# Normalised state-space layer followed by a thresholded mixture of experts

A Trainium2 kernel in raw Bass, and a series of changes to it. Each change is traced through the code, then its result is given.

For each of 16 batches the Activation engine normalises the rows, TensorE transposes and projects them, the Vector engine runs the state scan, and the normalised and base rows go to DRAM. The sync queue brings the sixteen expert weight units in, most of them through four slots of `ring`, and they are split into high and low fp16 parts under scales taken from their absolute sums or, for the last four, their largest absolute values. `zero_row(e)` forms expert e's output for a zero input, without `b2`, in a region of `zero_out`; `zero_rows` copies these regions into `g_bc`, and `add_zero_row` adds them into `c_bc`. The Activation engine then searches thresholds digit by digit, after which 39 tiles of 256 gathered rows pass through the experts, with GpSimd gathering, TensorE multiplying, the Activation engine applying Gelu, and the Vector engine splitting and draining. PSUM tensors change roles between phases, and every handover between engines is ordered by hand-counted semaphores.

## The inputs

The reference program's inputs, by name, type and shape:

~~~text
L0_attn_u: float32 [16, 512, 256]
L0_attn_log_lambda: float32 [64]
L0_attn_B_w: float32 [64, 256]
L0_attn_C_w: float32 [256, 64]
L0_attn_D: float32 [256]
L0_ffn_waff: float32 [8, 256]
L0_ffn_W1: float32 [8, 256, 1024]
L0_ffn_b1: float32 [8, 1024]
L0_ffn_W2: float32 [8, 1024, 256]
L0_ffn_b2: float32 [8, 256]
L0_ffn_affinity_threshold: float32 []
~~~

## The kernel

This version passes the check below. Parts that the changes do not touch are left out, as marked.

~~~python
import concourse.bass as bass
from concourse import mybir
from contextlib import ExitStack
F32 = mybir.dt.float32
F16 = mybir.dt.float16
I32 = mybir.dt.int32
ACT = mybir.ActivationFunctionType
ALU = mybir.AluOpType
AX = mybir.AxisListType
P = 128
def moe_ssm_kernel(nc, u, log_lambda, B_w, C_w, D_w, waff, W1, b1, W2, b2, threshold, out, xn_dram, base_dram, num_dram):
    B, S, D = u.shape
    N = B_w.shape[0]
    E, _, F = W1.shape
    Q = S // P
    T = B * Q
    TE = T * E
    TOKENS = B * S
    K = D // P
    C = F // P
    W = 2 * P
    NT = TOKENS // W + E - 1
    NS = 2 * NT
    PAIRS = B // 2
    UW = K * F
    NE = N + E
    QD = Q * D
    assert N == 64 and B * E == P and K * F == C * D and PAIRS == E and NT % 2 == 1
    EPS = 1e-5
    XS = 2.0 ** 11
    NEAR = -(2.0 ** -25)
    UNITS = 2 * E
    LATE = 4
    EARLY = UNITS - LATE
    PEEL = 10
# ... lines 36 to 42 left out
    with ExitStack() as ctx:
        def sb(name, cols, dt=F32, rows=P):
            return ctx.enter_context(nc.sbuf_tensor(name, [rows, cols], dt))
        def sem(name):
            return ctx.enter_context(nc.semaphore(name))
        def part(t, off, n):
            return t[:, off:off + n]
        area = sb("area", 4 * E * UW // 2)
        ring = sb("ring", 4 * UW)
# ... lines 52 to 64 left out
        lam = sb("lam", 4)
        lam_c = lam[:, 3:4]
        small = sb("small", 96)
        bmax = sb("bmax", 2 * E)
        rstd = sb("rstd", T)
        exps = sb("exps", UNITS, I32)
        exp_h = sb("exp_h", E, I32)
        tmp_i = sb("tmp_i", 2 * E, I32)
        wnorm = sb("wnorm", E)
        thr_bc = sb("thr_bc", 1)
        wsum = sb("wsum", UNITS + 2)
        wmax = sb("wmax", UNITS)
        scale_w = sb("scale_w", UNITS)
        inv_in = sb("inv_in", E)
        h_scale = sb("h_scale", E)
# ... lines 80 to 92 left out
        def high(e, w, off, n):
            return area16[:, w * HALF16 + e * 2 * UW + off:w * HALF16 + e * 2 * UW + off + n]
        def low(e, w, off, n):
            return area16[:, w * HALF16 + e * 2 * UW + UW + off:w * HALF16 + e * 2 * UW + UW + off + n]
        def xn_(b):
            return part(area, b // 2 * 4 * QD + b % 2 * QD, QD)
        def xu_(b):
            return part(area, b // 2 * 4 * QD + 2 * QD + b % 2 * QD, QD)
        def xn_cols(i):
            return part(area, i * 4 * QD, 2 * QD)
        def xu_cols(i):
            return part(area, i * 4 * QD + 2 * QD, 2 * QD)
        TG = T // 4
        PLANE = TG * NS // 2
        lo16 = [part(area, (UNITS - 4) * UW + n * TG * P // 2, TG * P // 2).bitcast(F16).rearrange("p (l t) -> p l t", t=TG)
                for n in range(4)]
        plane_at = (UNITS - 2) * UW
        assert T * P // 2 <= 2 * UW and 3 * PLANE <= UW
        raw = [part(ring, n * UW, UW) for n in range(4)]
# ... lines 112 to 142 left out
        def raw_at(n):
            return {14: g_bc, 15: part(area, (UNITS - 1) * UW, UW)}.get(n, raw[n % 4])
        o = 3 * UW
        st_b = ring[0:N, o:o + D]
# ... lines 147 to 152 left out
        HW = C * W
# ... lines 154 to 158 left out
        og = [part(ring, 3 * HW + (2 + n) * 2 * D, 2 * D) for n in range(2)]
        bg = [part(work, n * 2 * D, 2 * D) for n in range(2)]
        xg = [part(work, 2 * QD + n * 2 * D, 2 * D) for n in range(2)]
        xhi, xlo = [[part(work, 3 * QD + (2 * m + n) * D, D).bitcast(F16).rearrange("p (k t) -> p k t", k=K)
                     for n in range(2)] for m in range(2)]
        def psum(name, cols):
            return ctx.enter_context(nc.psum_tensor(name, [P, cols], F32))
        ps_t = psum("ps_t", 2 * S)
        ps_bu0 = psum("ps_bu0", S)
        ps_bu1 = psum("ps_bu1", S)
        ps_y = psum("ps_y", QD)
        ps_num = psum("ps_num", TE)
        ps_g = psum("ps_g", TE)
        ps_bu = [ps_bu0, ps_bu1]
        AFF_AT = TE - 1
        ps_h = [ps_t[:, 0:512], ps_t[:, 512:1024], ps_y[:, 0:512], ps_y[:, 512:1024]]
        CQ = C // 4
        QW = CQ * W
        ps_x = [ps_num, ps_g]
        ps_o = ps_bu
        s = {n: sem(n) for n in (
            "p_early", "p_late", "consts", "pe_const", "dve_const", "act_const", "lam_exp",
            "x_in0", "x_in1", "x_in2", "x_in3", "x_in4", "x_in5", "x_in6", "x_in7", "x_in8",
            "w_in0", "w_in1", "w_in2", "w_in3", "w_late",
            "ve_ok", "std", "rstd_ok", "xn_ok", "xt_ok", "xt_out", "bu_ok", "scan_ok", "num_ok", "y_ok", "dx_ok", "base_ok",
            "xn_out0", "xn_out1", "xn_out2", "xn_out3", "xn_out4", "xn_out5", "xn_out6", "xn_out7",
            "base_out0", "base_out1", "base_out2", "base_out3", "base_out4", "base_out5", "base_out6", "base_out7",
            "wsum_ok", "bound_ok", "wscale_ok", "whi_ok", "wlo_ok", "g_pe", "g_out", "c_ok", "b1_ok",
            "irep_ok", "low_ok", "dve_chain", "r_pool", "bmax_ok", "bmax_out", "bmax_in", "bmax_used", "scales_ok",
            "xnorm_ok", "xroot_ok", "gelu_ok", "aff_ok", "affsum_ok", "rows_t", "aff_t", "rows_ok", "oh_ok", "counts_ok", "exp_ok",
            "search", "key_hi_ok", "hi_found", "key_lo_ok", "lo_found", "places_ok", "plane_used", "idx_ok",
            "kept_ok", "kept_t", "kept_read", "slots_ok", "kept_inv", "mask_ok",
            "gx0", "gx1", "gb0", "gb1", "sc0", "sc1", "ix", "ib", "gates", "cleared",
            "f_xt", "f_xhi", "f_xlo", "f_h", "f_gelu", "f_hhi", "f_hlo", "f_y", "f_yr", "f_ym", "f_o")}
        def zero_out(i):
            return [ps_t[:, S:S + 2 * D], ps_g[:, 0:2 * D], ps_bu0[:, 0:2 * D], ps_bu1[:, 0:2 * D]][i]
        block = ctx.enter_context(nc.Block())
        w_in = [s[f"w_in{n}"] for n in range(4)]
        base_out = [s[f"base_out{n}"] for n in range(8)]
        xn_out = [s[f"xn_out{n}"] for n in range(8)]
        def wait(eng, sm, v):
            if not (isinstance(v, int) and v <= 0):
                eng.wait_ge(sm, v)
        def every_q(x, q):
            return x.rearrange("n (p q) -> n q p", q=Q)[:, q, :]
        def unit(n):
            return n % E, n // E
        SUMS = (1, 2, 3, 4, 6, 7, 8, 9, 10, 11, 12, 14)
        HIGHS = (3, 4, 5, 6, 7, 8, 9, 11, 12, 13, 14, 15)
        def xn_free(eng, i):
            eng.wait_ge(xn_out[i], 16)
            eng.wait_ge(s["dx_ok"], 2 * (2 * i + 2))
            eng.wait_ge(s["xt_ok"], K * (2 * i + 2))
        def home_free(eng, n):
            if n >= EARLY:
                eng.wait_ge(s["kept_inv"], 1)
            if n % 2 == 1:
                eng.wait_ge(base_out[n // 2], 16)
            elif n < EARLY:
                xn_free(eng, n // 2)
        @block.sync
        def _(sp):
            def u_in(i):
                sp.dma_start(xu_cols(i).rearrange("p (b c) -> p b c", b=2), u_v[:, 2 * i:2 * i + 2, :]).then_inc(s[f"x_in{i + 1}"], 16)
            def raw_in(n):
                e, w = unit(n)
                if n == 14:
                    sp.wait_ge(s["wsum_ok"], EARLY)
                    sp.wait_ge(s["wscale_ok"], EARLY)
                elif n == 15:
                    sp.wait_ge(base_out[7], 16)
# ... lines 230 to 236 left out
            def xn_store(i):
                sp.wait_ge(s["xn_ok"], 2 * i + 2)
                sp.dma_start(xn_v[:, 2 * i:2 * i + 2, :], xn_cols(i).rearrange("p (b c) -> p b c", b=2)).then_inc(xn_out[i], 16)
            def base_store(i):
                sp.wait_ge(s["base_ok"], 2 * i + 2)
                sp.dma_start(base_v[:, 2 * i:2 * i + 2, :], xu_cols(i).rearrange("p (b c) -> p b c", b=2)).then_inc(base_out[i], 16)
# ... lines 243 to 289 left out
            sp.wait_ge(s["slots_ok"], 1)
            for n in range(EARLY, UNITS):
                if n > EARLY:
                    sp.wait_ge(s["wlo_ok"], n)
                sp.dma_start(raw_late.rearrange("p (c d) -> p c d", c=C), w2_v[unit(n)[0]]).then_inc(s["w_late"], 16)
        @block.gpsimd
        def _(pool):
            g = nc.gpsimd
            link_n = [0]
            def link(ins):
                link_n[0] += 1
                ins.then_inc(s["r_pool"], 1)
                pool.wait_ge(s["r_pool"], link_n[0])
# ... lines 303 to 318 left out
            def gate(before):
                wait(pool, s["gates"], before)
                g.tensor_tensor(cnt[:, 5:6], ones[:, 0:1], ones[:, 0:1], ALU.add).then_inc(s["gates"], 1)
# ... lines 322 to 341 left out
            def add_zero_row(e):
                pool.wait_ge(s["g_out"], e // 2 + 1)
                wait(pool, s["c_ok"], e)
                g.tensor_tensor(c_bc[:, :], c_bc[:, :], g_bc[:, e * D:(e + 1) * D], ALU.add).then_inc(s["c_ok"], 1)
# ... lines 346 to 354 left out
            def is_tile(j):
                return not isinstance(j, int) or 0 <= j < NT
            def rows_in(m, r, gate_no):
                wait(pool, s["f_xt"], m - 1)
# ... lines 359 to 362 left out
                for h in range(2):
                    g.indirect_dma_start(out=xg[r % 2][:, h * D:(h + 1) * D], out_offset=None, in_=xn_dram,
                                         in_offset=bass.IndirectOffsetOnAxis(
                                             ap=idx_x[:, 2 * r + h:2 * r + h + 1], axis=0),
                                         bounds_check=bound, oob_is_err=False).then_inc(gx[r % 2], 16)
                return gate_no + 2
            def out_and_base(t_out, t_base, ro, rb, gate_no):
                if is_tile(t_out):
# ... lines 371 to 382 left out
                if is_tile(t_base):
# ... lines 384 to 386 left out
                    for h in range(2):
                        g.indirect_dma_start(out=bg[rb % 2][:, h * D:(h + 1) * D], out_offset=None, in_=base_dram,
                                             in_offset=bass.IndirectOffsetOnAxis(
                                                 ap=idx_b[:, 2 * rb + h:2 * rb + h + 1], axis=0),
                                             bounds_check=bound, oob_is_err=False).then_inc(gb[rb % 2], 16)
                return gate_no
            def step(m, r, gate_no):
                if is_tile(m):
                    gate_no = rows_in(m, r, gate_no)
                return out_and_base(m - 5, m - 3, (r + 3) % 4, (r + 1) % 4, gate_no)
            gates = 0
            for m in range(3):
# ... lines 399 to 406 left out
            for m in range(3, 5):
                gates = step(m, m % 4, gates)
            for m in range(5, 8):
                gates = rows_in(m, m % 4, gates)
            for m in range(5, 8):
                gates = out_and_base(m - 5, m - 3, (m + 3) % 4, (m + 1) % 4, gates)
            with pool.Fori(2, NT // 4) as i:
                for r in range(4):
                    step(i * 4 + r, r, i * 16 + (gates - 32 + 4 * r))
            gates += 4 * (NT // 4 * 4 - 8)
            for m in range(NT // 4 * 4, NT + 5):
                gates = step(m, m % 4, gates)
            for p in range(2):
                pool.wait_ge(sc[p], 32 * ((NT + 1 - p) // 2))
        @block.scalar
        def _(act):
# ... lines 423 to 431 left out
            def deviation(i):
                cols = slice(2 * i * Q, (2 * i + 2) * Q)
                act.wait_ge(s["ve_ok"], i + 1)
                a.activation(rstd[:, cols], ve[:, cols], ACT.Sqrt).then_inc(s["std"], 1)
            def normal(b):
                act.wait_ge(s["rstd_ok"], b // 2 + 1)
                for q in range(Q):
                    t = b * Q + q
                    last = a.activation(xn_(b)[:, q * D:(q + 1) * D], xu_(b)[:, q * D:(q + 1) * D], ACT.Identity,
                                        scale=rstd[:, t:t + 1], bias=nmr[:, t:t + 1])
                last.then_inc(s["xn_ok"], 1)
            def turned(b):
                for k in range(K):
                    act.wait_ge(s["xt_ok"], K * b + k + 1)
                    wait(act, s["bu_ok"], b - 1)
                    a.copy(xnt[b % 2][:, k, :], ps_t[:, k * S:(k + 1) * S]).then_inc(s["xt_out"], 1)
            def weight_sum(n):
                act.wait_ge(w_in[n % 4], 16 * (n // 4 + 1))
                wait(act, s["wsum_ok"], n)
                a.activation(junk, raw_at(n), ACT.Abs, accum_out=wsum[:, n:n + 1]).then_inc(s["wsum_ok"], 1)
            def high_part(n, src):
                e, w = unit(n)
                act.wait_ge(s["wscale_ok"], min(n, EARLY) + 1)
                home_free(act, n)
                a.activation(high(e, w, 0, UW), src, ACT.Copy, scale=scale_w[:, n:n + 1]).then_inc(s["whi_ok"], 1)
            def zero_rows(i):
                act.wait_ge(s["g_pe"], E if i == 3 else E - 1)
                act.wait_ge(s["wsum_ok"], EARLY + 1)
                a.copy(g_bc[:, 2 * i * D:(2 * i + 2) * D], zero_out(i)).then_inc(s["g_out"], 1)
            deviation(0)
            normal(0)
            normal(1)
            turned(0)
            act.wait_ge(s["p_early"], 4 * 16)
            a.activation(lam[0:N, 1:2], lam[0:N, 0:1], ACT.Exp, scale=-1.0).then_inc(s["lam_exp"], 1)
            for b in range(B):
                if b % 2 == 0 and b // 2 + 1 < PAIRS:
                    deviation(b // 2 + 1)
                if b + 1 < B:
                    turned(b + 1)
                if b + 2 < B:
                    normal(b + 2)
                if b == 1:
                    act.wait_ge(s["b1_ok"], 1)
                    a.activation(small[:, 0:E], ps_g[:, 0:E], ACT.Sqrt).then_inc(s["act_const"], 1)
                    a.activation(gelu_b[:, :], b1t[:, :], ACT.Gelu).then_inc(s["gelu_ok"], 1)
                if b == 13:
                    act.wait_ge(s["xnorm_ok"], 1)
                    a.activation(sq0, xnorm, ACT.Sqrt).then_inc(s["xroot_ok"], 1)
                if b in HIGHS:
                    high_part(HIGHS.index(b), raw_at(HIGHS.index(b)))
                if b in SUMS:
                    weight_sum(SUMS.index(b))
            a.activation(small[:, 62:63], lam_c, ACT.Exp)
            act.wait_ge(s["aff_ok"], 1)
            a.activation(signs, aff, ACT.Copy, accum_out=small[:, 16:17]).then_inc(s["affsum_ok"], 1)
            act.wait_ge(s["rows_t"], 1)
            a.copy(a_rows, ps_t[:, 0:S]).then_inc(s["rows_ok"], 1)
            act.wait_ge(s["aff_t"], 1)
            a.activation(small[:, 20:21], ps_num[:, AFF_AT:AFF_AT + 1], ACT.Exp, scale=-1.0 / (TOKENS * E), bias=thr_bc[:, :]).then_inc(s["exp_ok"], 1)
            a.activation(small[:, 62:63], lam_c, ACT.Gelu)
            bias, total, above, shift = [search[:, n:n + 1] for n in range(4)]
            chain = [0]
            def then(ins):
                chain[0] += 1
                ins.then_inc(s["search"], 1)
                act.wait_ge(s["search"], chain[0])
            def find(keys, digits, found, between):
                for n in range(digits):
                    then(a.activation(signs, keys, ACT.Sign, bias=bias, accum_out=total))
                    then(a.activation(above, total, ACT.Sign, bias=shift))
                    last = a.activation(bias, above, ACT.Identity, scale=-(2.0 ** (digits - 2 - n)), bias=bias)
                    if n < digits - 1:
                        then(last)
                        if between:
                            between(n)
                last.then_inc(found, 1)
            def second_half(n):
                if n == 4:
                    for i in range(3):
                        zero_rows(i)
                if n == 5:
                    split_x(0, 0)
                    zero_rows(3)
            def split_x(j, p):
                act.wait_ge(s["f_xt"], j + 1)
                if not (isinstance(j, int) and j < 2):
                    act.wait_ge(s["f_h"], (j - 1) * 4)
                a.activation(xhi[p].rearrange("p k t -> p (k t)"), ps_x[p][:, 0:K * W], ACT.Copy,
                             scale=XS).then_inc(s["f_xhi"], 1)
            def hidden(j):
                e = act.value_load(tile_expert[0:1, bass.ds(j, 1)], min_val=0, max_val=E - 1)
                for qt in range(4):
                    act.wait_ge(s["f_h"], j * 4 + (1 + qt))
                    if not (isinstance(j, int) and j < 1):
                        act.wait_ge(s["f_hlo"], (j - 1) * 4 + (1 + qt))
                    for c in range(qt * CQ, (qt + 1) * CQ):
                        ins = a.activation(h32[:, c * W:(c + 1) * W], ps_h[qt][:, c % CQ * W:(c % CQ + 1) * W], ACT.Gelu,
                                           bias=b1t[:, bass.ds(e * C + c, 1)], scale=inv_in[:, bass.ds(e, 1)])
                    ins.then_inc(s["f_gelu"], 1)
            def step(j, p):
                if isinstance(j, int) and j in (3, 4):
                    hidden(j)
                    split_x(j + 1, 1 - p)
                else:
                    split_x(j + 1, 1 - p)
                    hidden(j)
                if isinstance(j, int) and 4 <= j < 4 + LATE:
                    act.wait_ge(s["w_late"], 16 * (j - 3))
                    high_part(EARLY + j - 4, raw_late)
            act.wait_ge(s["key_hi_ok"], 1)
            find(key_hi, 14, s["hi_found"], None)
            act.wait_ge(s["key_lo_ok"], 1)
            find(key_hi, 16, s["lo_found"], second_half)
            act.wait_ge(s["wsum_ok"], UNITS)
            act.wait_ge(s["scales_ok"], 1)
            for j in range(PEEL):
                step(j, j % 2)
            with act.Fori(PEEL // 2, NT // 2) as i:
                for p in range(2):
                    step(i * 2 + p, p)
            hidden(NT - 1)
        @block.tensor
        def _(pe):
            t = nc.tensor
            pe.wait_ge(s["consts"], 1)
            def turn(b):
                pe.wait_ge(s["xn_ok"], b + 1)
                for k in range(K):
                    wait(pe, s["xt_out"], K * (b - 1) + k + 1)
                    for q in range(Q):
                        last = t.transpose(every_q(ps_t[:, k * S:(k + 1) * S], q),
                                           xn_(b)[:, q * D + k * P:q * D + (k + 1) * P], ident[:])
                    last.then_inc(s["xt_ok"], 1)
            turn(0)
            pe.wait_ge(s["p_early"], 4 * 16)
            for k in range(K):
                t.transpose(ps_bu1[:, k * N:(k + 1) * N], st_b[:, k * P:(k + 1) * P], ident[0:N, 0:N])
            for k in range(K):
                t.transpose(ps_bu1[0:N, 128 + k * P:128 + (k + 1) * P], st_c[:, k, :], ident[:])
            for k in range(K):
                last = t.transpose(ps_bu1[:, 384 + k * E:384 + (k + 1) * E], st_w[:, k * P:(k + 1) * P], ident[0:E, 0:E])
            last.then_inc(s["pe_const"], 1)
            def states_in(b):
                pe.wait_ge(s["xt_out"], K * (b + 1))
                wait(pe, s["scan_ok"], b - 1)
                for k in range(K):
                    last = t.matmul(ps_bu[b % 2][0:NE, :], bwk[:, k, :], xnt[b % 2][:, k, :], start=(k == 0), stop=(k == K - 1))
                last.then_inc(s["bu_ok"], 1)
            def routed(b):
                pe.wait_ge(s["scan_ok"], b + 1)
                for q in range(Q):
                    last = t.transpose(ps_num[:, q * P + b * E:q * P + (b + 1) * E], every_q(hs[b % 2][N:NE, :], q),
                                       ident[N:NE, N:NE])
                last.then_inc(s["num_ok"], 1)
            def states_out(b):
                pe.wait_ge(s["scan_ok"], b + 1)
                wait(pe, s["base_ok"], b)
                for q in range(Q):
                    last = t.matmul(ps_y[:, q * D:(q + 1) * D], every_q(hs[b % 2][0:N, :], q), ct[0:N, :],
                                    start=True, stop=True)
                last.then_inc(s["y_ok"], 1)
            def constants():
                pe.wait_ge(s["p_late"], 4 * 16)
                t.matmul(ps_g[:, 128:128 + D], ones[0:E, :], st_b2, start=True, stop=True)
                t.transpose(ps_g[:, 384:384 + E * C], st_b1, ident[0:E * C, 0:E * C])
                for k in range(K):
                    last = t.matmul(ps_g[:, 0:E], ones[:], watsq[:, k * E:(k + 1) * E], start=(k == 0), stop=(k == K - 1))
                last.then_inc(s["pe_const"], 1)
            def bound(n, dst):
                return t.matmul(dst, wsum[:, n:n + 1].to_broadcast([P, P]), ident[:], start=True, stop=True)
            pe.wait_ge(s["dve_const"], 1)
            for b in range(B):
                if b + 1 < B:
                    turn(b + 1)
                states_in(b)
                if b == 0:
                    constants()
                if b > 0:
                    routed(b - 1)
                    if b < B - 1:
                        states_out(b - 1)
                if b - 1 in SUMS:
                    n = SUMS.index(b - 1)
                    pe.wait_ge(s["wsum_ok"], n + 1)
                    pe.wait_ge(s["dve_const"], 2)
                    wait(pe, s["wscale_ok"], n)
                    bound(n, ps_g[:, 0:P]).then_inc(s["bound_ok"], 1)
            routed(B - 1)
            pe.wait_ge(s["aff_ok"], 1)
            pe.wait_ge(s["xt_out"], K * B)
            for q in range(Q):
                last = t.transpose(every_q(ps_t[:, 0:S], q), aff[:, q * P:(q + 1) * P], ident[:])
            last.then_inc(s["rows_t"], 1)
            pe.wait_ge(s["affsum_ok"], 1)
            t.matmul(ps_num[:, AFF_AT:AFF_AT + 1], ones[:], small[:, 16:17], start=True, stop=True).then_inc(s["aff_t"], 1)
            states_out(B - 2)
            def zero_row(e):
                n = E + e
                pe.wait_ge(w_in[n % 4], 16 * (n // 4 + 1))
                pe.wait_ge(s["gelu_ok"], 1)
                if e == 2:
                    pe.wait_ge(s["wscale_ok"], EARLY)
                if e == 4:
                    pe.wait_ge(s["places_ok"], 1)
                for c in range(C):
                    last = t.matmul(zero_out(e // 2)[:, e % 2 * D:(e % 2 + 1) * D],
                                    gelu_b[:, e * C + c:e * C + c + 1].to_broadcast([P, P]),
                                    raw_at(n)[:, c * D:(c + 1) * D], start=(c == 0), stop=(c == C - 1))
                last.then_inc(s["g_pe"], 1)
            def tokens_of(g):
                pe.wait_ge(s["places_ok"], g + 1)
                pe.wait_ge(s["exp_ok"], 1)
                for i in range(TG):
                    last = t.matmul(ps_num[:, g * NS:(g + 1) * NS], lo16[g][:, :, i], planes[g][:, :, i],
                                    start=(i == 0), stop=(i == TG - 1))
                last.then_inc(s["plane_used"], 1)
            zero_row(0)
            zero_row(1)
            pe.wait_ge(s["oh_ok"], 1)
            pe.wait_ge(s["consts"], 2)
            pe.wait_ge(s["scan_ok"], B)
            t.matmul(ps_bu0[:, 0:E], tri16[:], rc16[:], start=True, stop=True)
            t.matmul(ps_bu1[:, 0:E], ones16[:], rc16[:], start=True, stop=True).then_inc(s["counts_ok"], 1)
            states_out(B - 1)
            zero_row(2)
            zero_row(3)
            tokens_of(0)
            zero_row(4)
            tokens_of(1)
            zero_row(5)
            tokens_of(2)
            zero_row(6)
            tokens_of(3)
            zero_row(7)
            def kept_rows():
                pe.wait_ge(s["kept_ok"], 1)
                for q in range(Q):
                    last = t.transpose(ps_num[:, q * P:(q + 1) * P], every_q(eq_rows, q), ident[:])
                last.then_inc(s["kept_t"], 1)
            def late_bounds():
                pe.wait_ge(s["wsum_ok"], UNITS)
                for n in range(EARLY, UNITS):
                    last = bound(n, ps_bu1[:, (n - EARLY) * P:(n - EARLY + 1) * P])
                last.then_inc(s["bound_ok"], 1)
            def kept_slots():
                pe.wait_ge(s["slots_ok"], 1)
                for i in range(T):
                    last = t.matmul(ps_g[:, 0:NS], lo16[i // TG][:, :, i % TG], planes[i // TG][:, :, i % TG], start=(i == 0), stop=(i == T - 1))
                last.then_inc(s["kept_inv"], 1)
            gx = [s["gx0"], s["gx1"]]
            def rows_t(j, p, k):
                pe.wait_ge(gx[p], k * 32 + 32)
                if not (isinstance(j, int) and j < 2):
                    pe.wait_ge(s["f_xlo"], j - 1)
                for kk in range(K):
                    for h in range(2):
                        last = t.transpose(ps_x[p][:, kk * W + h * P:kk * W + (h + 1) * P],
                                           xg[p][:, h * D + kk * P:h * D + (kk + 1) * P], ident[:])
                last.then_inc(s["f_xt"], 1)
            def up(j, p):
                e = pe.value_load(tile_expert[0:1, bass.ds(j, 1)], min_val=0, max_val=E - 1)
# ... lines 694 to 730 left out
            pe.wait_ge(s["wlo_ok"], E)
            def step(j, p, k):
                first = j if isinstance(j, int) else PEEL
                if first == 0:
                    pe.wait_ge(s["g_out"], 2)
                if first not in (3, 4):
                    rows_t(j + 1, 1 - p, k + p)
                if first == 0:
                    pe.wait_ge(s["rows_ok"], 1)
                    pe.wait_ge(s["base_ok"], B)
                    pe.wait_ge(s["g_out"], PAIRS // 2)
                up(j, p)
                if first == 0:
                    late_bounds()
                if first == 3:
                    kept_rows()
                if first == 4:
                    pe.wait_ge(s["mask_ok"], 1)
                    rows_t(5, 1, 2)
                if first > 0:
                    down(j - 1, 1 - p)
                if first == 3:
                    pe.wait_ge(s["kept_read"], 1)
                    rows_t(4, 0, 2)
                    kept_slots()
            rows_t(0, 0, 0)
            for j in range(PEEL):
                step(j, j % 2, j // 2)
            with pe.Fori(PEEL // 2, NT // 2) as i:
                for p in range(2):
                    step(i * 2 + p, p, i)
            up(NT - 1, 0)
            down(NT - 2, 1)
            down(NT - 1, 0)
        @block.vector
        def _(dve):
            v = nc.vector
            link_n = [0]
            def link(ins):
                link_n[0] += 1
                ins.then_inc(s["dve_chain"], 1)
                dve.wait_ge(s["dve_chain"], link_n[0])
            def power_of_two(dst, src, n, exps):
                link(v.tensor_scalar(exps, src.bitcast(I32), 23, None, ALU.logical_shift_right))
                link(v.tensor_scalar(exps, exps, -1.0, 268.0, ALU.mult, ALU.add))
                link(v.tensor_scalar(exps, exps, 250.0, 4.0, ALU.min, ALU.max))
                link(v.tensor_scalar(dst.bitcast(I32), exps, 23, None, ALU.logical_shift_left))
            def moments(b):
                dve.wait_ge(s[f"x_in{b}" if b < 2 else f"x_in{b // 2 + 1}"], 16)
                for q in range(Q):
                    c = (b * Q + q) * 6
                    last = v.bn_stats(stats[:, c:c + 6], xu_(b)[:, q * D:(q + 1) * D])
                return last
            def variance(i):
                c0, c1 = 2 * i * Q, (2 * i + 2) * Q
                for c in range(c0, c1):
                    last = v.bn_aggr(mv[:, 2 * c:2 * c + 2], stats[:, c * 6:(c + 1) * 6])
                link(last)
                v.tensor_scalar(ve[:, c0:c1], mv[:, 2 * c0:2 * c1].rearrange("p (t m) -> p t m", m=2)[:, :, 1],
                                EPS, None, ALU.add).then_inc(s["ve_ok"], 1)
# ... lines 791 to 801 left out
            def states(b):
                dve.wait_ge(s["bu_ok"], b + 1)
                wait(dve, s["y_ok"], b - 1)
                v.tensor_tensor_scan(hs[b % 2][0:NE, :], lam_c[0:NE, :].to_broadcast([NE, S]), ps_bu[b % 2][0:NE, :], 0.0,
                                     ALU.mult, ALU.add).then_inc(s["scan_ok"], 1)
            def add_y(b):
                dve.wait_ge(s["y_ok"], b + 1)
                dve.wait_ge(s["dx_ok"], 2 * b + 2)
                v.tensor_tensor(xu_(b), ps_y[:, :], xu_(b), ALU.add).then_inc(s["base_ok"], 1)
            def scale_from(n, count, sums):
                m, ex = wmax[:, n:n + count], exps[:, n:n + count]
                link(v.tensor_reduce(m, sums.rearrange("p (n c) -> p n c", c=P), AX.X, ALU.max))
                link(v.tensor_scalar(ex, m.bitcast(I32), 23, None, ALU.logical_shift_right))
                link(v.tensor_scalar(ex, ex, -1.0, 268.0, ALU.mult, ALU.add))
                link(v.tensor_scalar(ex, ex, 250.0, 4.0, ALU.min, ALU.max))
                v.tensor_scalar(scale_w[:, n:n + count].bitcast(I32), ex, 23, None,
                                ALU.logical_shift_left).then_inc(s["wscale_ok"], 1)
            def weight_scales(n):
                dve.wait_ge(s["bound_ok"], n + 1)
                scale_from(n, 1, ps_g[:, 0:P])
            def late_scales():
                dve.wait_ge(s["bound_ok"], EARLY + 1)
                scale_from(EARLY, LATE, ps_bu1[:, 0:LATE * P])
            def low_part(n, src):
                e, w = unit(n)
                dve.wait_ge(s["whi_ok"], n + 1)
                home_free(dve, n)
                v.scalar_tensor_tensor(out=low(e, w, 0, UW), in0=src, scalar=scale_w[:, n:n + 1], in1=high(e, w, 0, UW),
                                       op0=ALU.mult, op1=ALU.subtract).then_inc(s["wlo_ok"], 1)
            late_order = (14, 12, 13, 15)
            def largest(n):
                dve.wait_ge(w_in[n % 4], 16 * (n // 4 + 1))
                dve.wait_ge(s["wsum_ok"], EARLY + list(late_order).index(n))
                v.tensor_reduce(wsum[:, n:n + 1], raw_at(n), AX.X, ALU.max, apply_absolute_value=True).then_inc(s["wsum_ok"], 1)
            def te(x):
                return x.rearrange("p (t e) -> p t e", e=E)
            def et(x):
                return x.rearrange("p (e t) -> p t e", e=E)
            def bt_(x):
                return x.rearrange("p (t a) -> p t a", a=1).to_broadcast([P, T, E])
            def be_(x):
                return x.rearrange("p (a e) -> p a e", a=1).to_broadcast([P, T, E])
            moments(0)
            link(moments(1))
# ... lines 846 to 850 left out
            dve.wait_ge(s["pe_const"], 1)
            v.tensor_copy(bwk[:, :, 0:N], ps_bu1[:, 0:K * N].rearrange("p (k n) -> p k n", k=K))
            v.tensor_copy(ct[0:N, :], ps_bu1[0:N, 128:128 + D])
            link(v.tensor_copy(bwk[:, :, N:NE], ps_bu1[:, 384:384 + K * E].rearrange("p (k n) -> p k n", k=K)))
            v.tensor_tensor(watsq.rearrange("p (k n) -> p k n", k=K), bwk[:, :, N:NE], bwk[:, :, N:NE], ALU.mult).then_inc(s["dve_const"], 1)
            dve.wait_ge(s["lam_exp"], 1)
# ... lines 857 to 859 left out
            def setup():
                dve.wait_ge(s["pe_const"], 2)
                v.tensor_copy(c_bc[:, :], ps_g[:, 128:128 + D])
                v.tensor_copy(b1t[:, :], ps_g[:, 384:384 + E * C]).then_inc(s["b1_ok"], 1)
                dve.wait_ge(s["b1_ok"], 1)
                v.tensor_reduce(bmax[:, 0:E], b1t[:, :].rearrange("p (e c) -> p e c", c=C), AX.X, ALU.max,
                                apply_absolute_value=True).then_inc(s["bmax_ok"], 1)
            def w_norms():
                dve.wait_ge(s["act_const"], 1)
                link(v.tensor_scalar(small[:, 8:16], small[:, 0:8], 1e-30, None, ALU.max))
                link(v.reciprocal(small[:, 24:32], small[:, 8:16]))
                v.tensor_tensor(small[:, 32:40], small[:, 24:32], ps_g[:, 0:E], ALU.mult).then_inc(s["dve_const"], 1)
                dve.wait_ge(s["dve_const"], 2)
                link(v.tensor_tensor(small[:, 8:16], small[:, 0:8], small[:, 32:40], ALU.add))
                link(v.tensor_scalar(wnorm[:, :], small[:, 8:16], 0.5, None, ALU.mult))
            def square_norms():
                var = mv[:, :].rearrange("p (b q m) -> p b q m", q=Q, m=2)[:, :, :, 1]
                link(v.tensor_tensor(newt[:, :], rstd[:, :], rstd[:, :], ALU.mult))
                v.tensor_tensor(xnorm.rearrange("p (q b) -> p b q", q=Q), newt[:, :].rearrange("p (b q) -> p b q", q=Q), var,
                                ALU.mult).then_inc(s["xnorm_ok"], 1)
            def norms():
                dve.wait_ge(s["xroot_ok"], 1)
                dve.wait_ge(s["xnorm_ok"], 1)
                link(v.tensor_scalar(sq1, sq0, 1e-30, None, ALU.max))
                link(v.reciprocal(ratio, sq1))
                link(v.tensor_tensor(sq1, ratio, xnorm, ALU.mult))
                link(v.tensor_tensor(ratio, sq1, sq0, ALU.add))
                link(v.tensor_scalar(xnorm, ratio, 0.5 * float(D) ** 0.5, None, ALU.mult))
            def denominators():
                link(v.tensor_tensor(te(den), bt_(xnorm), be_(wnorm[:, :]), ALU.mult))
                link(v.tensor_scalar(den, den, 1e-9, None, ALU.add))
                link(v.reciprocal(rden, den))
# ... lines 892 to 961 left out
            n_e, t_incl, adj, tiles_e = small[:, 0:8], small[:, 24:32], small[:, 32:40], small[:, 48:56]
            link(v.tensor_copy(end9[:, 1:E + 1], ps_bu1[:, 0:E]))
            link(v.tensor_tensor(n_e, end9[:, 1:E + 1], end9[:, 0:E], ALU.subtract))
            link(v.tensor_scalar(tiles_e, n_e, float(W - 1), None, ALU.add))
# ... lines 966 to 969 left out
            link(v.tensor_tensor(adj, t_incl, tiles_e, ALU.subtract))
            link(v.scalar_tensor_tensor(out=w9[:, 1:E + 1], in0=ps_bu0[:, 0:E], scalar=1.0, in1=so_far, op0=ALU.add, op1=ALU.add))
            link(v.tensor_tensor(n_e, ps_bu0[:, 0:E], w9[:, 0:E], ALU.subtract))
            link(v.scalar_tensor_tensor(out=adj, in0=adj, scalar=float(W), in1=n_e, op0=ALU.mult, op1=ALU.add))
            link(v.tensor_tensor(pos4.rearrange("p (e t) -> p e t", e=E), scan_e.rearrange("p (e t) -> p e t", e=E),
# ... lines 975 to 984 left out
            def places(g):
                def of(x, n):
                    return x.rearrange("p (a t) -> p a t", a=1).to_broadcast([P, n, TG])
                cols = slice(g * TG, (g + 1) * TG)
                if g == 0:
# ... lines 990 to 1052 left out
            def kept_mask():
                dve.wait_ge(s["kept_inv"], 1)
                dve.wait_ge(s["idx_ok"], 1)
                v.tensor_scalar(mask_slot, ps_g[:, 0:NS], 0.5, None, ALU.is_ge).then_inc(s["mask_ok"], 1)
            def tile_scales():
                ex_in = exps[:, 0:E]
                link(v.tensor_scalar(tmp_i[:, 0:E], ex_in, -1.0, 254.0 - 11.0, ALU.mult, ALU.add))
                link(v.tensor_scalar(tmp_i[:, 0:E], tmp_i[:, 0:E], 1.0, None, ALU.max))
                v.tensor_scalar(inv_in[:, :].bitcast(I32), tmp_i[:, 0:E], 23, None, ALU.logical_shift_left).then_inc(s["scales_ok"], 1)
                dve.wait_ge(s["scales_ok"], 1)
                link(v.scalar_tensor_tensor(out=small[:, 48:56], in0=inv_in[:, :], scalar=float(D) * 2.0 ** 15 * XS,
                                            in1=bmax[:, E:2 * E], op0=ALU.mult, op1=ALU.add))
                power_of_two(h_scale[:, :], small[:, 48:56], E, exp_h[:, :])
            def out_scales():
                dve.wait_ge(s["wscale_ok"], EARLY + 1)
                ex_out = exps[:, E:2 * E]
                link(v.scalar_tensor_tensor(out=tmp_i[:, 0:E], in0=ex_out, scalar=-1.0, in1=exp_h[:, :],
                                            op0=ALU.mult, op1=ALU.subtract))
                link(v.tensor_scalar(tmp_i[:, 0:E], tmp_i[:, 0:E], 381.0, None, ALU.add))
                link(v.tensor_scalar(tmp_i[:, 0:E], tmp_i[:, 0:E], 1.0, 254.0, ALU.max, ALU.min))
                link(v.tensor_scalar(inv_out[:, :].bitcast(I32), tmp_i[:, 0:E], 23, None, ALU.logical_shift_left))
            gb = [s["gb0"], s["gb1"]]
            sc = [s["sc0"], s["sc1"]]
            def x_low(j, p):
                dve.wait_ge(s["f_xhi"], j + 1)
                v.scalar_tensor_tensor(out=xlo[p].rearrange("p k t -> p (k t)"), in0=ps_x[p][:, 0:K * W], scalar=XS,
                                       in1=xhi[p].rearrange("p k t -> p (k t)"), op0=ALU.mult,
                                       op1=ALU.subtract).then_inc(s["f_xlo"], 1)
# ... lines 1081 to 1093 left out
            def drained(j, p):
                e = dve.value_load(tile_expert[0:1, bass.ds(j, 1)], min_val=0, max_val=E - 1)
                dve.wait_ge(s["f_y"], j + 1)
                for hs_ in halves:
                    last = v.scalar_tensor_tensor(out=yr[p][:, hs_], in0=ps_o[p][:, hs_], scalar=inv_out[:, bass.ds(e, 1)],
                                                  in1=g_bc[:, bass.ds(e * D, D)], op0=ALU.mult, op1=ALU.subtract)
                last.then_inc(s["f_yr"], 1)
            def result(j, p, k):
# ... lines 1102 to 1111 left out
                v.tensor_tensor(og[p].rearrange("p (h d) -> p h d", h=2), yr[p].rearrange("p (h d) -> p h d", h=2),
                                c_bc[:, :].rearrange("p (a d) -> p a d", a=1).to_broadcast([P, 2, D]),
                                ALU.add).then_inc(s["f_o"], 1)
            def step(j, p, k):
                x_low(j + 1, 1 - p)
                h_parts(j, p)
                if isinstance(j, int) and j < 4 + LATE:
                    low_part(EARLY + j - 4, raw_late)
                drained(j - 1, 1 - p)
                result(j - 1, 1 - p, k - 1 + p)
# ... lines 1122 to 1156 left out
            result(4, 0, 2)
            for j in range(6, PEEL):
                step(j, j % 2, j // 2)
            with dve.Fori(PEEL // 2, NT // 2) as i:
                for p in range(2):
                    step(i * 2 + p, p, i)
            h_parts(NT - 1, 0)
            drained(NT - 2, 1)
# ... lines 1165 to 1167 left out
_INS = ["L0_attn_u", "L0_attn_log_lambda", "L0_attn_B_w", "L0_attn_C_w", "L0_attn_D", "L0_ffn_waff",
        "L0_ffn_W1", "L0_ffn_b1", "L0_ffn_W2", "L0_ffn_b2", "L0_ffn_affinity_threshold"]
def kernel(**inputs):
# ... lines 1171 to 1175 left out
    for name in _INS:
# ... lines 1177 to 1180 left out
        args.append(nc.dram_tensor(name, a.shape, F32, kind="ExternalInput").ap())
    shape = inputs["L0_attn_u"].shape
    out = nc.dram_tensor("out", shape, F32, kind="ExternalOutput").ap()
    rows = [shape[0] * shape[1], shape[2]]
    xn = nc.dram_tensor("xn_rows", rows, F32).ap()
    base = nc.dram_tensor("base_rows", rows, F32).ap()
    num = nc.dram_tensor("router_rows", [shape[0] * inputs["L0_ffn_waff"].shape[0], shape[1]], F32).ap()
    moe_ssm_kernel(nc, *args, out, xn, base, num)
    r = _run(nc, [arrays], core_ids=[0])
    return r.results[0]["out"]
~~~

## The check

Each version is built for the chip and then run in the instruction-level simulator with its race detector on. The run must end, and the outputs must be finite and agree with the reference within bounds. A version can fail by a data race (a PSUM bank conflict among them), a semaphore race, a deadlock, NaN or inf, wrong values, a read of memory that it has not written, or a refusal by the build. The simulator fills memory that was never written with NaN and refuses most reads of bytes that still belong to an earlier tile.

## Change 1, to the kernel above

This one passes the check and is taken as given; a later change starts from it.

~~~diff
--- before.py
+++ after.py
@@ -191,7 +191,7 @@
             "gx0", "gx1", "gb0", "gb1", "sc0", "sc1", "ix", "ib", "gates", "cleared",
             "f_xt", "f_xhi", "f_xlo", "f_h", "f_gelu", "f_hhi", "f_hlo", "f_y", "f_yr", "f_ym", "f_o")}
         def zero_out(i):
-            return [ps_t[:, S:S + 2 * D], ps_g[:, 0:2 * D], ps_bu0[:, 0:2 * D], ps_bu1[:, 0:2 * D]][i]
+            return [ps_g[:, 0:2 * D], ps_t[:, S:S + 2 * D], ps_bu0[:, 0:2 * D], ps_bu1[:, 0:2 * D]][i]
         block = ctx.enter_context(nc.Block())
         w_in = [s[f"w_in{n}"] for n in range(4)]
         base_out = [s[f"base_out{n}"] for n in range(8)]
@@ -513,6 +513,12 @@
                 if n == 5:
                     split_x(0, 0)
                     zero_rows(3)
+                if n == 7:
+                    act.wait_ge(s["wsum_ok"], UNITS)
+                    act.wait_ge(s["scales_ok"], 1)
+                    step(0, 0)
+                if n == 9:
+                    step(1, 1)
             def split_x(j, p):
                 act.wait_ge(s["f_xt"], j + 1)
                 if not (isinstance(j, int) and j < 2):
@@ -543,9 +549,7 @@
             find(key_hi, 14, s["hi_found"], None)
             act.wait_ge(s["key_lo_ok"], 1)
             find(key_hi, 16, s["lo_found"], second_half)
-            act.wait_ge(s["wsum_ok"], UNITS)
-            act.wait_ge(s["scales_ok"], 1)
-            for j in range(PEEL):
+            for j in range(2, PEEL):
                 step(j, j % 2)
             with act.Fori(PEEL // 2, NT // 2) as i:
                 for p in range(2):
~~~

## Change 2, to the kernel above

~~~diff
--- before.py
+++ after.py
@@ -646,8 +646,8 @@
                     last = t.matmul(ps_num[:, g * NS:(g + 1) * NS], lo16[g][:, :, i], planes[g][:, :, i],
                                     start=(i == 0), stop=(i == TG - 1))
                 last.then_inc(s["plane_used"], 1)
-            zero_row(0)
-            zero_row(1)
+            zero_row(2)
+            zero_row(3)
             pe.wait_ge(s["oh_ok"], 1)
             pe.wait_ge(s["consts"], 2)
             pe.wait_ge(s["scan_ok"], B)
~~~

The change replaces the first two calls, `zero_row(0)` and `zero_row(1)`, with `zero_row(2)` and `zero_row(3)`, and leaves the later calls as they were. Two things are to be checked: whether each count of `g_pe` stands for the rows its waiters rely on, and whether `zero_out(0)` holds the rows of experts 0 and 1 when `zero_rows(0)` copies it into `g_bc`.

`zero_row` ends in `last.then_inc(s["g_pe"], 1)`, which counts calls and carries no expert number. TensorE's calls now run 2, 3, 2, 3, 4, 5, 6, 7, which is still eight. `zero_rows(i)` waits for `E - 1` = 7, or for `E` = 8 when `i == 3`, and both counts arrive. At 7 the finished calls are 2, 3, 2, 3, 4, 5, 6, so rows 0 and 1 stand behind no count.

Row e goes to `zero_out(e // 2)`, so only calls 0 and 1 would fill `zero_out(0)`, which is `ps_t[:, S:S + 2 * D]`. TensorE's last write there before the copy is `turn(B - 1)` at k = 1, a transpose of `xn_`. `zero_rows(0)` therefore puts transposed token values into `g_bc[:, 0:2 * D]`.

`drained` subtracts `g_bc[:, bass.ds(e * D, D)]` in tiles of expert e, while `add_zero_row(e)` adds the same columns to `c_bc`, which `result` adds for all tiles. In a tile of expert 2 the false terms of experts 0 and 1 stay in the sum. Every wait is met and the copied columns were written, so the output is finite and wrong.

Verdict: it gives wrong values.

Result: the version gave wrong values.

~~~text
output 0 (16, 512, 256): relative error 2.470e-01 (under 2e-2 is asked for); farthest at (8, 337, 194): 5.912095546722412 for 0.018101274967193604
~~~

## Change 3, on top of change 1

~~~diff
--- before.py
+++ after.py
@@ -191,7 +191,7 @@
             "gx0", "gx1", "gb0", "gb1", "sc0", "sc1", "ix", "ib", "gates", "cleared",
             "f_xt", "f_xhi", "f_xlo", "f_h", "f_gelu", "f_hhi", "f_hlo", "f_y", "f_yr", "f_ym", "f_o")}
         def zero_out(i):
-            return [ps_g[:, 0:2 * D], ps_t[:, S:S + 2 * D], ps_bu0[:, 0:2 * D], ps_bu1[:, 0:2 * D]][i]
+            return [ps_t[:, S:S + 2 * D], ps_g[:, 0:2 * D], ps_bu0[:, 0:2 * D], ps_bu1[:, 0:2 * D]][i]
         block = ctx.enter_context(nc.Block())
         w_in = [s[f"w_in{n}"] for n in range(4)]
         base_out = [s[f"base_out{n}"] for n in range(8)]
~~~

The change puts `zero_out` back in its order of `ps_t` first and `ps_g` second, keeping the two Activation steps inside the second `find`. Two things are to be checked: whether the `wscale_ok` wait at `e == 2` precedes the first `zero_row` write to `ps_g`, and whether `ps_t[:, S:S + 2 * D]` is free when `zero_row(0)` writes it and copied out before `up(0, 0)` reuses it.

`zero_row(e)` writes `zero_out(e // 2)`, so `ps_g` now belongs to rows 2 and 3. `weight_scales(n)` reads `ps_g[:, 0:P]`, and `scale_from` raises `wscale_ok` on its last instruction, after `link` has waited for the reduce. `late_scales` waits for `bound_ok` 13, raised by `late_bounds` in TensorE's step 0, so `EARLY` = 12 means twelve finished reads. `zero_row(2)` waits for that count before the first `zero_row` write to `ps_g`. `zero_rows(1)` brings `g_out` to 2, and TensorE waits for 2 before `rows_t(1, 1, 0)` writes `ps_x[1]`, which is `ps_g`.

`ps_t[:, S:S + 2 * D]` held the k = 1 transposes of `turn`. `turned` raises `xt_out` with each copy, and TensorE waits for `K * B` = 32 ahead of `zero_row(0)`. `zero_rows(0)` copies the columns at digit 4, once `g_pe` shows seven calls, rows 0 to 6. `up(0, 0)` follows the wait for `PAIRS // 2` = 4 on `g_out`. All four copies stand at digits 4 and 5, before `step(0, 0)` at digit 7, so they need nothing from that step.

Verdict: it passes the check.

Result: the version passed the check.

## Change 4, on top of change 3

~~~diff
--- before.py
+++ after.py
@@ -634,7 +634,7 @@
                 n = E + e
                 pe.wait_ge(w_in[n % 4], 16 * (n // 4 + 1))
                 pe.wait_ge(s["gelu_ok"], 1)
-                if e == 2:
+                if e == 0:
                     pe.wait_ge(s["wscale_ok"], EARLY)
                 if e == 4:
                     pe.wait_ge(s["places_ok"], 1)
~~~

The change moves the TensorE wait for `wscale_ok` to reach `EARLY` from `zero_row(2)` to `zero_row(0)`. Two things are to be checked: whether the Vector engine can raise `wscale_ok` to `EARLY` without any TensorE work issued from `zero_row(0)` on, and whether every `zero_row` write to `ps_g` still comes after that wait.

`weight_scales(n)` waits for `bound_ok` n + 1, and TensorE raises those counts in its batch loop where `b - 1 in SUMS`. `SUMS` has twelve entries and ends in 14, so the twelfth `bound` is issued at b = 15, ahead of every `zero_row`. `HIGHS` ends in 15, so at b = 15 the Activation engine's `high_part(11)` waits for `min(n, EARLY) + 1` = 12 on `wscale_ok`. After that loop the engine issues the copy that raises `affsum_ok`, and TensorE waits for `affsum_ok` before `states_out(B - 2)` and `zero_row(0)`. `wscale_ok` already stands at 12 when the moved wait is reached, so no circle can form.

`zero_out(1)` is `ps_g[:, 0:2 * D]`, filled by `zero_row(2)` and `zero_row(3)`. Both follow `zero_row(0)` in the TensorE stream, so the wait has been passed before either is issued. The twelfth count comes from the last instruction of `scale_from`, behind the linked reduce that reads `ps_g[:, 0:P]`. `late_scales` reads `ps_bu1`. The rows land in `ps_g` after its last scale reduction.

Verdict: it passes the check.

Result: the version passed the check.
